# Attention block, feed-forward block and residual graph layers on 128 nodes

A Trainium2 kernel in raw Bass, and a series of changes to it. Each change is traced through the code, then its result is given.

SP streams twenty-one weight groups into a ring of four `raw` slots. ACT rounds each chunk into a high part, and Pool or DVE subtracts to make the low part, in rings of five; `w_hi_ready`, `w_lo_pool` and `w_lo_dve` count the chunks. PE forms each weight product from high and low parts in PSUM banks `R` and `U`, and it also transposes activations into `T`, turns the attention probabilities and counts edges from one-hot rows. DVE and ACT read the banks out, while Pool prepares `rstd`, the adjacency matrices and the residual term `res`. Every engine runs its own straight program, ordered against the others only by semaphores whose waits name absolute counts.

## The inputs

The reference program's inputs, by name, type and shape:

~~~text
x: float32 [128, 512]
src: int32 [2176]
dst: int32 [2176]
L0_gnn_ln1_w: float32 [512]
L0_gnn_ln1_b: float32 [512]
L0_gnn_w_in: float32 [1536, 512]
L0_gnn_b_in: float32 [1536]
L0_gnn_w_out: float32 [512, 512]
L0_gnn_b_out: float32 [512]
L0_gnn_ln2_w: float32 [512]
L0_gnn_ln2_b: float32 [512]
L0_gnn_w1: float32 [2048, 512]
L0_gnn_b1: float32 [2048]
L0_gnn_w2: float32 [512, 2048]
L0_gnn_b2: float32 [512]
L1_gnn_W_self: float32 [512, 512]
L1_gnn_W_neigh: float32 [512, 512]
L1_gnn_bias: float32 [512]
L1_gnn_gamma: float32 [512]
L1_gnn_beta: float32 [512]
L2_gnn_W1: float32 [512, 512]
L2_gnn_b1: float32 [512]
L2_gnn_Ws: float32 [4, 512, 512]
L2_gnn_bs: float32 [4, 512]
L2_gnn_eps: float32 [5]
L3_gnn_W_gcn: float32 [512, 512]
L3_gnn_b_gcn: float32 [512]
L3_gnn_W_dense: float32 [512, 512]
L3_gnn_b_dense: float32 [512]
~~~

## The kernel

This version passes the check below. Parts that the changes do not touch are left out, as marked.

~~~python
from contextlib import ExitStack
import concourse.bass as bass
from concourse import mybir
ALU = mybir.AluOpType
ACT = mybir.ActivationFunctionType
F32 = mybir.dt.float32
F32R = mybir.dt.float32r
BF16 = mybir.dt.bfloat16
I32 = mybir.dt.int32
AX_X = mybir.AxisListType.X
P = 128
D = 512
C = D // P
HALF = D // 2
HEADS = 8
DH = D // HEADS
FF = 4 * D
EDGES = 2 * 1024 + P
EC = EDGES // P
GIN = 5
LN_EPS = 1e-5
NEG = 1e9
WARM = {"start": 10, "ln2": 10, "x1": 8, "x2": 18, "x3": 11}
RAW_RING = 4
SPLIT_RING = 5
GROUPS = (["q", "k", "v", "out"] + [f"up{j}" for j in range(4)] + [f"down{j}" for j in range(4)]
          + ["self", "neigh"] + [f"gin{i}" for i in range(GIN)] + ["gcn", "dense"])
G = {name: i for i, name in enumerate(GROUPS)}
PIECES = {"q": 4, "k": 2, "v": 2, "out": 2}
COLS = [("ln1_w", C), ("ln1_b", C), ("b_q", C), ("b_k", C), ("b_up", FF // P)]
COL = {}
for _name, _n in COLS:
    COL[_name] = sum(n for m, n in COLS[:[m for m, _ in COLS].index(_name)])
NCOL = sum(n for _, n in COLS)
ROWS = ["b_v", "b_out", "ln2_w", "ln2_b", "b_down", "gamma", "beta", "b_dense"]
ROW = {name: i for i, name in enumerate(ROWS)}
BK = 64
LO_AT = BK // 2
BIAS = ["l1"] + [f"gin{i}" for i in range(GIN)] + ["gcn", "dense"]
NB = len(BIAS)
LO_ON_POOL = {name: (0, 1) for name in GROUPS}
LO_ON_POOL["v"] = (0, 1, 2, 3)
LO_ON_POOL["out"] = (0, 1, 2)
def lo_count(name, on_pool, upto=C):
    return sum((k in LO_ON_POOL[g]) == on_pool for g in GROUPS[:G[name] + 1]
               for k in range(upto if g == name else C))
HEAD_ORDER = [0, 2, 1, 3, 4, 6, 5, 7]
LN1, LN2, LNX1, LNH, LNX2, LNX3, LNX4 = range(7)
(T_LN1, T_Q, T_K, T_O, T_LN2, T_UP, T_X1, T_GIN, T_X3, T_AGG) = (1, 2, 3, 4, 5, 6, 10, 11, 16, 17)
HI_FILLS = [T_LN1, T_O, T_LN2, T_X1, *range(T_GIN, T_GIN + GIN), T_X3, T_AGG]
(R_OUT, R_DOWN, R_L1, R_GIN, R_GCN, R_DENSE) = (1, 2, 3, 4, 9, 10)
def residual_gnn(nc, x, edges, cols, rows, bias_rows, eps, weights, out):
    with ExitStack() as ctx:
        def sb(name, shape, dt=F32):
            return ctx.enter_context(nc.sbuf_tensor(name, shape, dt))
        def sem(name):
            return ctx.enter_context(nc.semaphore(name))
        bank = [ctx.enter_context(nc.psum_tensor(f"bank{i}", [P, 512], F32)) for i in range(8)]
        T, R, U = bank[0:2], bank[2:4], bank[4:8]
# ... lines 60 to 101 left out
        with ExitStack() as attention:
            def tmp(name, shape, dt=F32):
                return attention.enter_context(nc.sbuf_tensor(name, shape, dt))
# ... lines 105 to 194 left out
        def hi(name):
            return w_hi[:, G[name] % SPLIT_RING]
        def lo(name):
            return w_lo[:, G[name] % SPLIT_RING]
        def raw_of(name):
            return raw[:, G[name] % RAW_RING]
        def loaded(name, c):
            return w_in[(name, c * PIECES.get(name, 1) // C)], 16
        def lo_made(name, c):
            on_pool = c in LO_ON_POOL[name]
            return (w_lo_pool if on_pool else w_lo_dve), lo_count(name, on_pool, c + 1)
        def two(t):
            return t[:, 0:HALF].rearrange("p (c n) -> p c n", c=2)
        def col(name, c):
            return col_sb[:, COL[name] + c:COL[name] + c + 1]
        def row(name, h=None):
            i = ROW[name]
            return row_sb[:, i, :] if h is None else row_sb[:, i, h * HALF:(h + 1) * HALF]
        def half(t, h):
            return t[:, h * HALF:(h + 1) * HALF]
        def chunk(t, c):
            return t[:, c * P:(c + 1) * P]
# ... lines 217 to 223 left out
        def _(sp):
            sp.dma_start(x_sb[:, :], x).then_inc(x_in, 16)
            for i, name in enumerate(GROUPS):
                if i >= RAW_RING:
                    before = GROUPS[i - RAW_RING]
                    sp.wait_ge(w_lo_pool, lo_count(before, True))
                    sp.wait_ge(w_lo_dve, lo_count(before, False))
                n = PIECES.get(name, 1)
                for p in range(n):
                    cs = slice(p * C // n, (p + 1) * C // n)
                    sp.dma_start(raw[:, i % RAW_RING, cs, :], weights[i, :, cs, :]).then_inc(w_in[(name, p)], 16)
                if name == "v":
                    sp.dma_start(row_sb[:, 0:2, :], rows[0:2, :].partition_broadcast(P)).then_inc(rows_in, 16)
                    sp.dma_start(eps_sb[:, :], eps.partition_broadcast(P)).then_inc(eps_in, 16)
                    sp.wait_ge(bias_zero, 1)
                    for at in (0, LO_AT):
                        sp.dma_start(bias_raw[at:at + NB, :], bias_rows).then_inc(bias_in, 16)
                if name == "out":
                    sp.dma_start(row_sb[:, 2:4, :], rows[2:4, :].partition_broadcast(P)).then_inc(ln2_rows_in, 16)
                if name == "up3":
                    sp.dma_start(row_sb[:, 4:, :], rows[4:, :].partition_broadcast(P)).then_inc(late_rows_in, 16)
            for h in range(2):
                sp.wait_ge(normed, 2 * 5 + h + 1)
                sp.dma_start(half(out, h), half(res, h)).then_inc(out_done, 16)
            sp.wait_ge(out_done, 32)
        @block.gpsimd
        def _(pool):
            done = [0]
            def link(ins):
                done[0] += 1
                ins.then_inc(pool_step, 1)
                pool.wait_ge(pool_step, done[0])
            def rsqrt_of_variance(i):
                pool.wait_ge(var_ready, i + 1)
                pool.tensor_tensor(rstd[:, i:i + 1], mv[:, i, 1:2], minus_half[:, :], ALU.pow)\
                    .then_inc(rstd_ready, 1)
            def split_lo(name, cs=range(C)):
                for c in (c for c in LO_ON_POOL[name] if c in cs):
                    pool.wait_ge(w_hi_ready, C * G[name] + c + 1)
                    pool.tensor_tensor(lo(name)[:, c, :], raw_of(name)[:, c, :], hi(name)[:, c, :].bitcast(F32),
                                       ALU.subtract).then_inc(w_lo_pool, 1)
            pool.memset(ones[:, :], 1.0).then_inc(ones_ready, 1)
            pool.memset(minus_half[:, :], -0.5)
            link(pool.memset(ident[:, :], 0.0))
            pool.affine_select(out=ident[:, :], in_=ident[:, :], compare_op=ALU.not_equal, fill=1.0, base=0,
                               pattern=[[-1, P]], channel_multiplier=1).then_inc(ident_ready, 1)
            pool.iota(iota[:, :], pattern=[[1, P]], base=0, channel_multiplier=0,
                      allow_small_or_imprecise_dtypes=True).then_inc(iota_ready, 1)
            pool.memset(bias_raw[:, :], 0.0).then_inc(bias_zero, 1)
            pool.memset(v_sb[:, :, DH:], 1.0).then_inc(v_ones_ready, 1)
            rsqrt_of_variance(LN1)
            split_lo("q")
            split_lo("k")
            split_lo("v")
            pool.wait_ge(x_in, 16)
            pool.wait_ge(rows_in, 16)
            pool.tensor_tensor(res[:, :], x_sb[:, :], row("b_out"), ALU.add).then_inc(res_ready, 1)
            split_lo("out")
            pool.wait_ge(deg_ready, 1)
            link(pool.tensor_tensor(dinv[:, :], deg[:, P:P + 1], minus_half[:, :], ALU.pow))
            pool.wait_ge(ident_ready, 1)
            pool.tensor_scalar(dinv_diag[:, :], ident[:, :], dinv[:, :], None, ALU.mult).then_inc(diag_ready, 1)
            split_lo("up0")
            split_lo("up1", [0])
            rsqrt_of_variance(LN2)
            split_lo("up1", [1])
            split_lo("up2")
            split_lo("up3")
            split_lo("down0")
            pool.wait_ge(late_rows_in, 16)
            for h in range(2):
                pool.wait_ge(rows_out[h], R_OUT)
            link(pool.tensor_tensor(res[:, :], x_sb[:, :], row("b_down"), ALU.add))
            pool.tensor_tensor(res[:, :], res[:, :], a_sb[:, :], ALU.add).then_inc(res_ready, 1)
            split_lo("down1")
            pool.wait_ge(eps_in, 16)
            link(pool.tensor_tensor(gin_adj[:, :, :], ident[:, :].unsqueeze(1).broadcast_to([P, GIN, P]),
                                    eps_sb[:, :].unsqueeze(2).broadcast_to([P, GIN, P]), ALU.mult))
            split_lo("down2")
            pool.wait_ge(count_ready, 1)
            pool.tensor_tensor(gin_adj[:, :, :], gin_adj[:, :, :],
                               count_i[:, :].unsqueeze(1).broadcast_to([P, GIN, P]), ALU.add)\
                .then_inc(gin_adj_ready, 1)
            split_lo("down3")
            link(pool.tensor_tensor(count[:, :], count_i[:, :], ident[:, :], ALU.subtract))
            pool.wait_ge(rdeg_ready, 1)
            pool.tensor_tensor(mean_adj[:, :], count[:, :], rdeg[:, :], ALU.mult).then_inc(mean_ready, 1)
            split_lo("self")
            rsqrt_of_variance(LNX1)
            split_lo("neigh")
            pool.wait_ge(normed, 2 * 2 + 2)
            pool.tensor_tensor(res[:, :], x1[:, :], row("beta"), ALU.add).then_inc(res_ready, 1)
            split_lo("gin0")
            split_lo("gin1")
            rsqrt_of_variance(LNH)
            rsqrt_of_variance(LNX2)
            split_lo("gin2")
            split_lo("gin3")
            link(pool.tensor_scalar(gcn_adj[:, :], count_i[:, :], dinv[:, :], None, ALU.mult))
            pool.wait_ge(dinv_row_ready, 1)
            pool.tensor_tensor(gcn_adj[:, :], gcn_adj[:, :], dinv_row[:, :], ALU.mult).then_inc(gcn_adj_ready, 1)
            split_lo("gin4")
            split_lo("gcn")
            split_lo("dense")
            rsqrt_of_variance(LNX3)
            pool.wait_ge(normed, 2 * 4 + 2)
            pool.tensor_tensor(res[:, :], xn[:, :], row("b_dense"), ALU.add).then_inc(res_ready, 1)
            rsqrt_of_variance(LNX4)
        @block.scalar
        def _(act):
# ... lines 334 to 336 left out
            def split_hi(name, cs):
                i = G[name]
                if cs[0] == 0 and i >= SPLIT_RING:
                    act.wait_ge(*group_used[GROUPS[i - SPLIT_RING]])
                act.wait_ge(*loaded(name, cs[-1]))
                lo_c, hi_c = cs[0], cs[-1] + 1
                act.activation(hi(name)[:, lo_c:hi_c, :], raw_of(name)[:, lo_c:hi_c, :], ACT.Copy)\
                    .then_inc(w_hi_ready, len(cs))
            def split_hi_group(name):
                split_hi(name, [0, 1])
                split_hi(name, [2, 3])
            def turned_hi_parts(n, scale=None, bias=None, halves=range(2)):
                for h in halves:
                    act.wait_ge(turned_full[h], n)
                    if bias is None:
                        ins = act.activation(xT_hi[:, 2 * h:2 * h + 2, :], two(T[h]), ACT.Copy)
                    else:
                        for c in range(2):
                            ins = act.activation(xT_hi[:, 2 * h + c, :], chunk(T[h], c), ACT.Identity,
                                                 bias=bias(2 * h + c), scale=scale(2 * h + c))
                    ins.then_inc(turned_hi[h], 1)
            def heads_turned(n, dst, bias):
                act.wait_ge(turned_full[0], n)
                for c in range(2):
                    ins = act.activation(dst[:, c, :], chunk(T[0], c), ACT.Identity, bias=bias(c))
                ins.then_inc(turned_out[0], 1)
            split_hi("q", [0])
            split_hi("q", [1])
            act.wait_ge(cols_in, 16)
            turned_hi_parts(T_LN1, lambda c: col("ln1_w", c), lambda c: col("ln1_b", c), halves=[0])
            split_hi("q", [2])
            split_hi("q", [3])
            split_hi_group("k")
            act.wait_ge(proj_full, 1)
            act.activation(q_sb[:, :], U[0][:, :], ACT.Copy).then_inc(q_rows, 1)
            split_hi("v", [0, 1])
            act.wait_ge(proj_full, 2)
            act.activation(k_sb[:, :], U[1][:, :], ACT.Copy).then_inc(k_rows, 1)
            heads_turned(T_Q, qT, lambda c: col("b_q", c))
            heads_turned(T_K, kT, lambda c: col("b_k", c))
            split_hi("v", [2, 3])
            split_hi_group("out")
            for i, h in enumerate(HEAD_ORDER):
                act.wait_ge(masked_ready, i + 1)
                act.activation(prob[:, h, :], masked[:, h, :], ACT.Exp, bias=neg_max[:, h:h + 1], scale=-1.0)\
                    .then_inc(prob_ready, 1)
            split_hi_group("up0")
            turned_hi_parts(T_O, halves=[1])
            split_hi_group("up1")
            split_hi_group("up2")
            split_hi_group("up3")
            turned_hi_parts(T_LN2, halves=[1])
            act.wait_ge(bias_in, 32)
            act.activation(bias_hl[:, :], bias_raw[:, :], ACT.Copy).then_inc(bias_hi_ready, 1)
            def up_to_sbuf(j):
                act.wait_ge(up_full, j + 1)
                if j >= 2:
                    act.wait_ge(turned_full[1], T_UP + j - 2)
                act.activation(up[:, j % 2, :], U[j][:, :], ACT.Copy).then_inc(up_rows, 1)
            def up_turned(j):
                act.wait_ge(turned_full[0], T_UP + j)
                if j >= 2:
                    act.wait_ge(up_ready, j - 1)
                for c in range(2):
                    ins = act.activation(up_act[:, j % 2, c, :], chunk(T[0], c), ACT.Relu, bias=col("b_up", C * j + c))
                ins.then_inc(turned_out[0], 1)
            def rows_to_h(r, function):
                for h in range(2):
                    act.wait_ge(rows_full[h], r)
                    act.activation(half(h_sb, h), R[h][:, 0:HALF], function).then_inc(rows_out[h], 1)
            up_to_sbuf(0)
            split_hi_group("down0")
# ... lines 409 to 421 left out
            for h in range(2):
                act.wait_ge(neigh_full, h + 1)
                act.activation(nT_hi[:, 2 * h:2 * h + 2, :], two(U[h]), ACT.Copy).then_inc(neigh_hi[h], 1)
            split_hi_group("gin0")
            split_hi_group("gin1")
# ... lines 427 to 433 left out
            for h in range(2):
                act.wait_ge(rows_out[h], R_GIN + GIN - 1)
                act.activation(half(a_sb, h), half(h_sb, h), ACT.Relu).then_inc(lse_ready, 1)
            act.wait_ge(max_ready, 1)
            act.wait_ge(lse_ready, 2)
            act.activation(a_sb[:, :], a_sb[:, :], ACT.Exp, bias=lsm[:, 0:1], accum_out=lsm[:, 1:2])\
                .then_inc(lse_ready, 1)
            act.wait_ge(lse_ready, 3)
            act.activation(lsm[:, 2:3], lsm[:, 1:2], ACT.Ln).then_inc(lse_ready, 1)
            act.wait_ge(lse_ready, 4)
            act.activation(lsm[:, 3:4], lsm[:, 2:3], ACT.Identity, bias=lsm[:, 0:1], scale=-1.0)\
                .then_inc(lse_ready, 1)
            act.wait_ge(lse_ready, 5)
            act.wait_ge(var_ready, LNX3 + 1)
            act.activation(half(xn, 1), half(xn, 1), ACT.Identity, bias=lsm[:, 3:4]).then_inc(shifted, 1)
            turned_hi_parts(T_X3)
            rows_to_h(R_GCN, ACT.Copy)
            turned_hi_parts(T_AGG)
        @block.tensor
        def _(pe):
            def turn(n, src, ready, first, between=None):
                for h in range(2):
                    pe.wait_ge(ready, first + h)
                    if n > 1:
                        pe.wait_ge(turned_out[h], n - 1)
                    for c in range(2):
                        ins = pe.transpose(chunk(T[h], c), chunk(src, 2 * h + c), ident[:, :])
                    ins.then_inc(turned_full[h], 1)
                    if h == 0 and between is not None:
                        between()
            def aggregate(n, src, adj, ready, first, bias=None, then=None):
                for h in range(2):
                    pe.wait_ge(turned_out[h], n - 1)
                    for c in range(2):
                        if bias is not None:
                            pe.matmul(chunk(T[h], c), bias_raw[0:NB, (2 * h + c) * P:(2 * h + c + 1) * P],
                                      pick[0:NB, BIAS.index(bias), :].bitcast(F32), start=True, stop=False)
                        if c == 0:
                            pe.wait_ge(ready[h], first[h])
                        ins = pe.matmul(chunk(T[h], c), chunk(src, 2 * h + c), adj, start=bias is None, stop=True)
                    ins.then_inc(turned_full[h], 1)
                    if then is not None:
                        then(h)
            def weights_there(name, c):
                pe.wait_ge(w_hi_ready, C * G[name] + c + 1)
                pe.wait_ge(*lo_made(name, c))
            def product(out, name, cols, x_hi, x_lo, start=True, stop=True, hi_there=None, lo_there=None):
                for c in range(C):
                    if hi_there is not None:
                        hi_there(c)
                        weights_there(name, c)
                    pe.matmul(out, x_hi[:, c, :], hi(name)[:, c, cols], start=(start and c == 0), stop=False)
                    pe.matmul(out, x_hi[:, c, :], lo(name)[:, c, cols], start=False, stop=False)
                for c in range(C):
                    if lo_there is not None:
                        lo_there(c)
                    ins = pe.matmul(out, x_lo[:, c, :], hi(name)[:, c, cols], start=False, stop=(stop and c == C - 1))
                return ins
            def turned_there(n):
                def hi_there(c):
                    if c % 2 == 0:
                        pe.wait_ge(turned_hi[c // 2], HI_FILLS.index(n) + 1)
                def lo_there(c):
                    if c % 2 == 0:
                        pe.wait_ge(turned_out[c // 2], n)
                return hi_there, lo_there
            def bias_row(name, r, h):
                pe.wait_ge(rows_out[h], r - 1)
                pe.matmul(R[h][:, 0:HALF], pick[:, BIAS.index(name), :], bias_hl[:, h * HALF:(h + 1) * HALF],
                          start=True, stop=False)
            def row_halves(name, x_hi, x_lo, order, there, r=None, start=(), full=True, into=R):
                hi_there, lo_there = there
                seen_hi, seen_lo = set(), set()
                for h, cs in order:
                    if h in start and cs[0] == 0 and r > 1:
                        pe.wait_ge(rows_out[h], r - 1)
                    at = slice(h * HALF, (h + 1) * HALF)
                    for c in cs:
                        if c not in seen_hi:
                            seen_hi.add(c)
                            hi_there(c)
                            weights_there(name, c)
                        pe.matmul(into[h][:, 0:HALF], x_hi[:, c, :], hi(name)[:, c, at],
                                  start=h in start and c == 0, stop=False)
                        pe.matmul(into[h][:, 0:HALF], x_hi[:, c, :], lo(name)[:, c, at], start=False, stop=False)
                    for c in cs:
                        if c not in seen_lo:
                            seen_lo.add(c)
                            lo_there(c)
                        ins = pe.matmul(into[h][:, 0:HALF], x_lo[:, c, :], hi(name)[:, c, at], start=False,
                                        stop=full and c == C - 1)
                    if full and cs[-1] == C - 1:
                        ins.then_inc(rows_full[h], 1)
            EVEN = [(0, (0, 1)), (1, (0, 1)), (0, (2, 3)), (1, (2, 3))]
            APART = [(0, (0, 1)), (1, (0,)), (0, (2, 3)), (1, (1, 2, 3))]
            def project_hi(i, name, cs):
                hi_there, lo_there = turned_there(T_LN1)
                for c in cs:
                    if i == 0:
                        hi_there(c)
                    pe.wait_ge(w_hi_ready, C * G[name] + c + 1)
                    pe.matmul(U[i][:, :], xT_hi[:, c, :], hi(name)[:, c, :], start=(c == 0), stop=False)
                for c in (sorted(cs, key=lambda c: c < 2) if i == 0 else cs):
                    if i == 0:
                        lo_there(c)
                    pe.matmul(U[i][:, :], xT_lo[:, c, :], hi(name)[:, c, :], start=False, stop=False)
            def project_lo(i, name):
                for c in range(C):
                    pe.wait_ge(*lo_made(name, c))
                    ins = pe.matmul(U[i][:, :], xT_hi[:, c, :], lo(name)[:, c, :], start=False, stop=(c == C - 1))
                ins.then_inc(proj_full, 1)
            def keep_warm(n):
                for _ in range(n):
                    pe.matmul(T[0][:, HALF:HALF + P], ones[:, :], ones[:, :], start=True, stop=True)
            def turn_rows(n, src, ready):
                pe.wait_ge(ready, 1)
                for h in range(2):
                    pe.wait_ge(turned_out[h], n - 1)
                    for c in range(2):
                        ins = pe.transpose(chunk(T[h], c), chunk(src, 2 * h + c), ident[:, :])
                    ins.then_inc(turned_full[h], 1)
# ... lines 555 to 566 left out
            def count_edges(es):
                for e in es:
                    pe.wait_ge(src_ready, e + 1)
                    pe.wait_ge(dst_ready, e + 1)
                    ins = pe.matmul(U[3][:, 0:P], hot_src[:, e, :], hot_dst[:, e, :], start=False, stop=(e == EC - 1))
                return ins
            pe.wait_ge(ident_b_ready, 1)
            pe.matmul(U[3][:, 0:P], ident_b[:, :], ident_b[:, :], start=True, stop=False)
            count_edges(range(0, 4))
            score_bank = [R[0], R[1], U[0], U[1]]
            for h in range(HEADS):
                if h % 4 == 0:
                    pe.wait_ge(turned_out[h // 4], T_K)
                at_row = (h % 2) * DH
                b = score_bank[2 * (h // 4) + h % 2]
                at = (h % 4) // 2
                ins = pe.matmul(b[:, at * P:(at + 1) * P], qT[at_row:at_row + DH, h // 2, :],
                                kT[at_row:at_row + DH, h // 2, :], start=True, stop=True)
                if h % 4 >= 2:
                    ins.then_inc(scores_full, 1)
            count_edges(range(4, EC)).then_inc(count_full, 1)
            project_hi(2, "v", range(2, C))
            pe.wait_ge(count_ready, 1)
            pe.wait_ge(ones_ready, 1)
            pe.matmul(U[3][:, 0:P], ones[:, :], count_i[:, :], start=True, stop=True)
            pe.matmul(U[3][:, P:P + 1], count_i[:, :], ones[:, 0:1], start=True, stop=True).then_inc(deg_full, 1)
            project_lo(2, "v")
            prob_bank = [R[0], R[1], U[3], T[0]]
            def turn_prob(i):
                if i == 2:
                    pe.wait_ge(deg_ready, 1)
                pe.wait_ge(prob_ready, 2 * i + 2)
                for k in range(2):
                    ins = pe.transpose(chunk(prob_bank[i], k), prob[:, HEAD_ORDER[2 * i + k], :], ident[:, :])
                ins.then_inc(probT_full, 1)
            def attend(i):
                pe.wait_ge(probT_ready, i + 1)
                for h in HEAD_ORDER[2 * i:2 * i + 2]:
                    at = (h % 4) * (DH + 1)
                    ins = pe.matmul(U[h // 4][:, at:at + DH + 1], probT[:, h, :], v_sb[:, h, :], start=True, stop=True)
                if i % 2:
                    ins.then_inc(o_full, 1)
            turn_prob(0)
            turn_prob(1)
            turn_prob(2)
            turn_prob(3)
            pe.wait_ge(v_ready, 1)
            pe.wait_ge(v_ones_ready, 1)
            attend(0)
            attend(1)
            attend(2)
            attend(3)
            def residual_of_attention():
                pe.wait_ge(res_ready, 1)
                pe.matmul(R[1][:, 0:HALF], ident[:, :], half(res, 1), start=True, stop=False)
            turn(T_O, o_sb, o_ready, 1, between=residual_of_attention)
            row_halves("out", xT_hi, xT_lo, APART, turned_there(T_O), r=R_OUT, start=[0])
            keep_warm(WARM["ln2"])
            pe.wait_ge(diag_ready, 1)
            pe.matmul(U[3][:, 0:P], ones[:, :], dinv_diag[:, :], start=True, stop=True).then_inc(dinv_full, 1)
            turn(T_LN2, xn, normed, 3)
            def up_block(j):
                hi_there, lo_there = turned_there(T_LN2)
                if j == 3:
                    pe.wait_ge(dinv_row_ready, 1)
                product(U[j][:, :], f"up{j}", slice(0, D), xT_hi, xT_lo, hi_there=hi_there, lo_there=lo_there)\
                    .then_inc(up_full, 1)
            def turn_up(j):
                pe.wait_ge(up_rows, j + 1)
                for h in range(2):
                    pe.wait_ge(turned_out[h], T_UP + j - 1)
                    for c in range(2):
                        ins = pe.transpose(chunk(T[h], c), up[:, j % 2, (2 * h + c) * P:(2 * h + c + 1) * P], ident[:, :])
                    ins.then_inc(turned_full[h], 1)
            def down_block(j):
                def hi_there(c):
                    if c == 0:
                        pe.wait_ge(up_hi, j + 1)
                def lo_there(c):
                    if c == 0:
                        pe.wait_ge(up_ready, j + 1)
# ... lines 648 to 670 left out
            keep_warm(WARM["x1"])
            pe.wait_ge(bias_ready, 1)
            for h in range(2):
                bias_row("l1", R_L1, h)
# ... lines 675 to 681 left out
            def neigh_hi_there(c):
                if c % 2 == 0:
                    pe.wait_ge(neigh_hi[c // 2], 1)
            def neigh_lo_there(c):
                if c % 2 == 0:
                    pe.wait_ge(neigh_out[c // 2], 1)
# ... lines 688 to 704 left out
        def _(dve):
            done = [0]
            first_half = [0]
            def mark(ins):
                done[0] += 1
                ins.then_inc(dve_step, 1)
            def link(ins):
                mark(ins)
                dve.wait_ge(dve_step, done[0])
            def stats(i, h, src):
                mark(dve.bn_stats(stat[:, i, h, :], src))
                if h == 0:
                    first_half[0] = done[0]
            def take_epsilon(i):
                dve.wait_ge(dve_step, first_half[0])
                mark(dve.tensor_scalar(stat[:, i, 0, 2:3], stat[:, i, 0, 2:3], LN_EPS * D, None, ALU.add))
            def mean_and_variance(i):
                dve.wait_ge(dve_step, done[0])
                dve.bn_aggr(mv[:, i, :], stat[:, i, :, :].rearrange("p a b -> p (a b)")).then_inc(var_ready, 1)
                dve.wait_ge(var_ready, i + 1)
            def mean_and_rstd(i):
                mean_and_variance(i)
                dve.wait_ge(rstd_ready, i + 1)
            def apply(i, src, dst, before_second=None):
                for h in range(2):
                    if h == 1 and before_second is not None:
                        dve.wait_ge(*before_second)
                    dve.tensor_scalar(half(dst, h), src[h], mv[:, i, 0:1], rstd[:, i:i + 1],
                                      ALU.subtract, ALU.mult).then_inc(normed, 1)
            def split_lo(name, cs=range(C)):
                for c in cs:
                    if c not in LO_ON_POOL[name]:
                        dve.wait_ge(w_hi_ready, C * G[name] + c + 1)
                        dve.tensor_tensor(lo(name)[:, c, :], raw_of(name)[:, c, :], hi(name)[:, c, :].bitcast(F32),
                                          ALU.subtract).then_inc(w_lo_dve, 1)
            def turned_lo_parts(n, first_hi=False):
                if first_hi:
                    dve.wait_ge(turned_full[0], n)
                    dve.tensor_copy(xT_hi[:, 0:2, :], two(T[0])).then_inc(turned_hi[0], 1)
                for h in range(2):
                    dve.wait_ge(turned_full[h], n)
                    dve.wait_ge(turned_hi[h], HI_FILLS.index(n) + 1)
                    dve.tensor_tensor(xT_lo[:, 2 * h:2 * h + 2, :], two(T[h]),
                                      xT_hi[:, 2 * h:2 * h + 2, :].bitcast(F32), ALU.subtract)\
                        .then_inc(turned_out[h], 1)
            def turned_affine_parts(n, scale, bias):
                for h in (1, 0):
# ... lines 752 to 762 left out
                    dve.tensor_tensor(xT_lo[:, pair, :], xT[:, pair, :], xT_hi[:, pair, :].bitcast(F32),
                                      ALU.subtract).then_inc(turned_out[h], 1)
            def heads_turned(n, dst, bias):
                dve.wait_ge(turned_full[1], n)
                for c in range(2, 4):
                    ins = dve.tensor_scalar(dst[:, c, :], chunk(T[1], c - 2), bias(c), None, ALU.add)
                ins.then_inc(turned_out[1], 1)
            mark(dve.memset(zeros[:, :], 0.0))
            mark(dve.memset(minus_one[:, :], -1.0))
            dve.wait_ge(ident_ready, 1)
            dve.tensor_copy(ident_b[:, :], ident[:, :]).then_inc(ident_b_ready, 1)
            dve.tensor_tensor(pick[:, :, :], ident[0:BK, 0:NB].unsqueeze(2).broadcast_to([BK, NB, P]),
                              ident[0:BK, LO_AT:LO_AT + NB].unsqueeze(2).broadcast_to([BK, NB, P]), ALU.add)\
                .then_inc(pick_ready, 1)
            dve.wait_ge(x_in, 16)
            for h in range(2):
                stats(LN1, h, half(x_sb, h))
# ... lines 780 to 784 left out
            dve.wait_ge(iota_ready, 1)
            def one_hot(dst, at, es, ready):
                for e in es:
                    dve.tensor_scalar(dst[:, e, :], iota[:, :], edge_f[:, at + e:at + e + 1], None,
                                      ALU.is_equal).then_inc(ready, 1)
            one_hot(hot_src, 0, range(0, 4), src_ready)
            dve.wait_ge(cols_in, 16)
# ... lines 792 to 805 left out
            for i, h in enumerate(HEAD_ORDER):
# ... lines 807 to 811 left out
                dve.tensor_tensor_reduce(masked[:, h, :], chunk(score_bank[i // 2], i % 2), mask[:, :],
                                         -(DH ** -0.5), 3.0e38, ALU.add, ALU.min,
                                         neg_max[:, h:h + 1]).then_inc(masked_ready, 1)
            prob_bank = [R[0], R[1], U[3], T[0]]
            def probT_to_sbuf(i):
                dve.wait_ge(probT_full, i + 1)
                h = HEAD_ORDER[2 * i]
                dve.tensor_copy(probT[:, h:h + 3:2, :], two(prob_bank[i])).then_inc(probT_ready, 1)
            def normalise_o(g):
                dve.wait_ge(o_full, g + 1)
                heads = U[g][:, 0:4 * (DH + 1)].rearrange("p (h d) -> p h d", h=4)
                link(dve.reciprocal(rsum[:, 4 * g:4 * g + 4], heads[:, :, DH]))
                dve.tensor_tensor(half(o_sb, g).rearrange("p (h d) -> p h d", h=4), heads[:, :, 0:DH],
                                  rsum[:, 4 * g:4 * g + 4].unsqueeze(2).broadcast_to([P, 4, DH]),
                                  ALU.mult).then_inc(o_ready, 1)
            dve.wait_ge(proj_full, 3)
            dve.wait_ge(rows_in, 16)
            dve.tensor_tensor(v_sb[:, :, 0:DH], U[2][:, :].rearrange("p (h d) -> p h d", h=HEADS),
                              row("b_v").rearrange("p (h d) -> p h d", h=HEADS), ALU.add).then_inc(v_ready, 1)
            probT_to_sbuf(0)
            probT_to_sbuf(1)
            probT_to_sbuf(2)
            probT_to_sbuf(3)
            split_lo("out")
            normalise_o(0)
            normalise_o(1)
            turned_lo_parts(T_O, first_hi=True)
            split_lo("up0")
            dve.wait_ge(res_ready, 1)
            dve.wait_ge(rows_full[0], R_OUT)
            dve.tensor_tensor(half(a_sb, 0), R[0][:, 0:HALF], half(res, 0), ALU.add).then_inc(rows_out[0], 1)
            dve.wait_ge(rows_out[0], R_OUT)
            stats(LN2, 0, half(a_sb, 0))
            dve.wait_ge(rows_full[1], R_OUT)
            stats(LN2, 1, R[1][:, 0:HALF])
            take_epsilon(LN2)
            mean_and_variance(LN2)
            for h, a_half in enumerate([half(a_sb, 0), R[1][:, 0:HALF]]):
                dve.wait_ge(ln2_rows_in, 16)
                mark(dve.scalar_tensor_tensor(half(xn, h), a_half, mv[:, LN2, 0:1], row("ln2_w", h),
                                              ALU.subtract, ALU.mult))
            dve.wait_ge(dve_step, done[0])
            dve.wait_ge(rstd_ready, LN2 + 1)
            for h in range(2):
                dve.scalar_tensor_tensor(half(xn, h), half(xn, h), rstd[:, LN2:LN2 + 1], row("ln2_b", h),
                                         ALU.mult, ALU.add).then_inc(normed, 1)
            turned_lo_parts(T_LN2, first_hi=True)
            split_lo("up1")
            dve.tensor_copy(half(a_sb, 1), R[1][:, 0:HALF]).then_inc(rows_out[1], 1)
            dve.wait_ge(dinv_full, 1)
            dve.tensor_copy(dinv_row[:, :], U[3][:, 0:P]).then_inc(dinv_row_ready, 1)
# ... lines 863 to 882 left out
            up_turned(1)
            dve.wait_ge(bias_hi_ready, 1)
            dve.tensor_tensor(bias_hl[LO_AT:, :], bias_raw[LO_AT:, :], bias_hl[LO_AT:, :].bitcast(F32), ALU.subtract)\
                .then_inc(bias_ready, 1)
            split_lo("down2")
            up_turned(2)
            split_lo("down3")
            up_turned(3)
            split_lo("self")
            dve.wait_ge(res_ready, 2)
            for h in range(2):
                dve.wait_ge(rows_full[h], R_DOWN)
                dve.tensor_tensor(half(x1, h), R[h][:, 0:HALF], half(res, h), ALU.add).then_inc(rows_out[h], 1)
                dve.wait_ge(rows_out[h], R_DOWN)
                stats(LNX1, h, half(x1, h))
# ... lines 898 to 902 left out
            for h in range(2):
                dve.wait_ge(neigh_hi[h], 1)
                dve.tensor_tensor(nT_lo[:, 2 * h:2 * h + 2, :], two(U[h]), nT_hi[:, 2 * h:2 * h + 2, :].bitcast(F32),
                                  ALU.subtract).then_inc(neigh_out[h], 1)
            split_lo("neigh")
            split_lo("gin0")
# ... lines 909 to 913 left out
            mean_and_variance(LNH)
            dve.wait_ge(res_ready, 3)
            for h in range(2):
                dve.scalar_tensor_tensor(half(xn, h), R[h][:, 0:HALF], mv[:, LNH, 0:1], row("gamma", h),
                                         ALU.subtract, ALU.mult).then_inc(rows_out[h], 1)
            dve.wait_ge(rstd_ready, LNH + 1)
            for h in range(2):
# ... lines 921 to 933 left out
            for h in range(2):
                dve.wait_ge(rows_full[h], R_GIN + GIN - 1)
                dve.tensor_tensor_reduce(half(h_sb, h), R[h][:, 0:HALF], zeros[:, :], 1.0, 0.0,
                                         ALU.add, ALU.max, half_max[:, h:h + 1]).then_inc(rows_out[h], 1)
                dve.wait_ge(rows_out[h], R_GIN + GIN - 1)
                if h == 1:
# ... lines 940 to 955 left out
            turned_lo_parts(T_AGG)
            dve.wait_ge(res_ready, 4)
            dve.wait_ge(rows_full[0], R_DENSE)
            link(dve.tensor_tensor(half(res, 0), U[0][:, 0:HALF], half(res, 0), ALU.add))
# ... lines 960 to 965 left out
def kernel(**inputs):
# ... lines 967 to 994 left out
    args = [nc.dram_tensor(k, v.shape, mybir.dt.from_np(v.dtype), kind="ExternalInput").ap()
            for k, v in arrays.items()]
    result = nc.dram_tensor("out_x", (P, D), F32, kind="ExternalOutput").ap()
# ... lines 998 to 1001 left out
~~~

## The check

Each version is built for the chip and then run in the instruction-level simulator with its race detector on. The run must end, and the outputs must be finite and agree with the reference within bounds. A version can fail by a data race (a PSUM bank conflict among them), a semaphore race, a deadlock, NaN or inf, wrong values, a read of memory that it has not written, or a refusal by the build. The simulator fills memory that was never written with NaN and refuses most reads of bytes that still belong to an earlier tile.

## Change 1, to the kernel above

~~~diff
--- before.py
+++ after.py
@@ -40,7 +40,7 @@
 NB = len(BIAS)
 LO_ON_POOL = {name: (0, 1) for name in GROUPS}
 LO_ON_POOL["v"] = (0, 1, 2, 3)
-LO_ON_POOL["out"] = (0, 1, 2)
+LO_ON_POOL["out"] = (0, 1, 2, 3)
 def lo_count(name, on_pool, upto=C):
     return sum((k in LO_ON_POOL[g]) == on_pool for g in GROUPS[:G[name] + 1]
                for k in range(upto if g == name else C))
@@ -451,7 +451,7 @@
             turned_hi_parts(T_AGG)
         @block.tensor
         def _(pe):
-            def turn(n, src, ready, first, between=None):
+            def turn(n, src, ready, first):
                 for h in range(2):
                     pe.wait_ge(ready, first + h)
                     if n > 1:
@@ -459,8 +459,6 @@
                     for c in range(2):
                         ins = pe.transpose(chunk(T[h], c), chunk(src, 2 * h + c), ident[:, :])
                     ins.then_inc(turned_full[h], 1)
-                    if h == 0 and between is not None:
-                        between()
             def aggregate(n, src, adj, ready, first, bias=None, then=None):
                 for h in range(2):
                     pe.wait_ge(turned_out[h], n - 1)
@@ -586,15 +584,17 @@
                     ins.then_inc(scores_full, 1)
             count_edges(range(4, EC)).then_inc(count_full, 1)
             project_hi(2, "v", range(2, C))
+            project_lo(2, "v")
             pe.wait_ge(count_ready, 1)
             pe.wait_ge(ones_ready, 1)
             pe.matmul(U[3][:, 0:P], ones[:, :], count_i[:, :], start=True, stop=True)
             pe.matmul(U[3][:, P:P + 1], count_i[:, :], ones[:, 0:1], start=True, stop=True).then_inc(deg_full, 1)
-            project_lo(2, "v")
             prob_bank = [R[0], R[1], U[3], T[0]]
             def turn_prob(i):
                 if i == 2:
                     pe.wait_ge(deg_ready, 1)
+                if i == 3:
+                    pe.wait_ge(v_ready, 1)
                 pe.wait_ge(prob_ready, 2 * i + 2)
                 for k in range(2):
                     ins = pe.transpose(chunk(prob_bank[i], k), prob[:, HEAD_ORDER[2 * i + k], :], ident[:, :])
@@ -609,17 +609,16 @@
             turn_prob(0)
             turn_prob(1)
             turn_prob(2)
-            turn_prob(3)
             pe.wait_ge(v_ready, 1)
             pe.wait_ge(v_ones_ready, 1)
             attend(0)
             attend(1)
             attend(2)
             attend(3)
-            def residual_of_attention():
-                pe.wait_ge(res_ready, 1)
-                pe.matmul(R[1][:, 0:HALF], ident[:, :], half(res, 1), start=True, stop=False)
-            turn(T_O, o_sb, o_ready, 1, between=residual_of_attention)
+            pe.wait_ge(res_ready, 1)
+            pe.wait_ge(pick_ready, 1)
+            pe.matmul(R[1][:, 0:HALF], ident[:, :], half(res, 1), start=True, stop=False)
+            turn(T_O, o_sb, o_ready, 1)
             row_halves("out", xT_hi, xT_lo, APART, turned_there(T_O), r=R_OUT, start=[0])
             keep_warm(WARM["ln2"])
             pe.wait_ge(diag_ready, 1)
@@ -824,15 +823,14 @@
                 dve.tensor_tensor(half(o_sb, g).rearrange("p (h d) -> p h d", h=4), heads[:, :, 0:DH],
                                   rsum[:, 4 * g:4 * g + 4].unsqueeze(2).broadcast_to([P, 4, DH]),
                                   ALU.mult).then_inc(o_ready, 1)
+            probT_to_sbuf(0)
+            probT_to_sbuf(1)
             dve.wait_ge(proj_full, 3)
             dve.wait_ge(rows_in, 16)
             dve.tensor_tensor(v_sb[:, :, 0:DH], U[2][:, :].rearrange("p (h d) -> p h d", h=HEADS),
                               row("b_v").rearrange("p (h d) -> p h d", h=HEADS), ALU.add).then_inc(v_ready, 1)
-            probT_to_sbuf(0)
-            probT_to_sbuf(1)
             probT_to_sbuf(2)
             probT_to_sbuf(3)
-            split_lo("out")
             normalise_o(0)
             normalise_o(1)
             turned_lo_parts(T_O, first_hi=True)
~~~

The change gives all of `out`'s low-part splitting to Pool, reorders the `v` projection and `probT` copies, takes out the `turn_prob(3)` call, adds a `v_ready` wait inside `turn_prob`, and issues the residual matmul before `turn(T_O, ...)`. Two things are to be checked: whether `probT_full` reaches every count that `probT_to_sbuf` waits for, and whether `R[1]` has been read out before the residual matmul overwrites it.

`turn_prob` ends in `ins.then_inc(probT_full, 1)`, one increment per call. PE now calls `turn_prob(0)`, `turn_prob(1)` and `turn_prob(2)`, so the count ends at 3, and the new wait under `if i == 3:` is never issued. DVE still calls `probT_to_sbuf(3)`, which waits for `probT_full` of `i + 1` = 4.

DVE stops there with `probT_ready` at 3. PE passes `attend(2)` and parks in `attend(3)`, which needs `probT_ready` of 4. `turn(T_O, o_sb, o_ready, 1)` stands behind it, so ACT, after `split_hi_group("up0")`, waits in `turned_hi_parts(T_O, halves=[1])`. Pool then waits in `split_lo("up1", [0])` for `w_hi_ready` of 4 * 5 + 1 = 21, which ACT's next call would give. No engine can move.

`R[1]` holds probability pair 1. `attend(1)` holds PE until `probT_ready` is 2, the count raised by the DVE copy out of `R[1]`, and the residual matmul comes later in PE order. That place is ordered, but PE never gets to the matmul.

Verdict: it deadlocks.

Result: the version deadlocked.

~~~text
DeadlockException: Deadlock detected!
simulate(): machine quiescent with 29 timeline(s) still parked — deadlock:
  core 0 I-1611: parked on SemWait { wait: SyncWait { sync_type: semaphore, id: 186, ant_name: Some("probT_full"), wait_mode: sem_ge_imm, wait_value: Some(4), wait_reg: None }, receive_overhead_ns: 7 }
  core 0 I-1613: parked on DeviceAcquire { device: Engine { engine: DVE, component: WAIT_STAGE }, role: OTHER, parts: DeviceParts { mask: 65535, mode: 0 } }
  core 0 I-1615: parked on DeviceAcquire { device: Engine { engine: DVE, component: WAIT_STAGE }, role: OTHER, parts: DeviceParts { mask: 65535, mode: 0 } }
  core 0 I-1617: parked on DeviceAcquire { device: Engine { engine: DVE, component: WAIT_STAGE }, role: OTHER, parts: DeviceParts { mask: 65535, mode: 0 } }
[cut]
~~~

## Change 2, to the kernel above

~~~diff
--- before.py
+++ after.py
@@ -40,7 +40,7 @@
 NB = len(BIAS)
 LO_ON_POOL = {name: (0, 1) for name in GROUPS}
 LO_ON_POOL["v"] = (0, 1, 2, 3)
-LO_ON_POOL["out"] = (0, 1, 2)
+LO_ON_POOL["out"] = (0, 1, 2, 3)
 def lo_count(name, on_pool, upto=C):
     return sum((k in LO_ON_POOL[g]) == on_pool for g in GROUPS[:G[name] + 1]
                for k in range(upto if g == name else C))
@@ -274,27 +274,26 @@
             rsqrt_of_variance(LN1)
             split_lo("q")
             split_lo("k")
+            pool.wait_ge(bias_hi_ready, 1)
+            pool.wait_ge(w_lo_pool, lo_count("k", True))
+            pool.tensor_tensor(bias_hl[LO_AT:, :], bias_raw[LO_AT:, :], bias_hl[LO_AT:, :].bitcast(F32), ALU.subtract)\
+                .then_inc(bias_ready, 1)
+            pool.wait_ge(bias_ready, 1)
             split_lo("v")
-            pool.wait_ge(x_in, 16)
-            pool.wait_ge(rows_in, 16)
-            pool.tensor_tensor(res[:, :], x_sb[:, :], row("b_out"), ALU.add).then_inc(res_ready, 1)
             split_lo("out")
+            split_lo("up0")
+            rsqrt_of_variance(LN2)
+            split_lo("up1")
             pool.wait_ge(deg_ready, 1)
             link(pool.tensor_tensor(dinv[:, :], deg[:, P:P + 1], minus_half[:, :], ALU.pow))
             pool.wait_ge(ident_ready, 1)
             pool.tensor_scalar(dinv_diag[:, :], ident[:, :], dinv[:, :], None, ALU.mult).then_inc(diag_ready, 1)
-            split_lo("up0")
-            split_lo("up1", [0])
-            rsqrt_of_variance(LN2)
-            split_lo("up1", [1])
             split_lo("up2")
             split_lo("up3")
             split_lo("down0")
-            pool.wait_ge(late_rows_in, 16)
             for h in range(2):
                 pool.wait_ge(rows_out[h], R_OUT)
-            link(pool.tensor_tensor(res[:, :], x_sb[:, :], row("b_down"), ALU.add))
-            pool.tensor_tensor(res[:, :], res[:, :], a_sb[:, :], ALU.add).then_inc(res_ready, 1)
+            pool.tensor_tensor(res[:, :], x_sb[:, :], a_sb[:, :], ALU.add).then_inc(res_ready, 1)
             split_lo("down1")
             pool.wait_ge(eps_in, 16)
             link(pool.tensor_tensor(gin_adj[:, :, :], ident[:, :].unsqueeze(1).broadcast_to([P, GIN, P]),
@@ -311,6 +310,7 @@
             split_lo("self")
             rsqrt_of_variance(LNX1)
             split_lo("neigh")
+            pool.wait_ge(late_rows_in, 16)
             pool.wait_ge(normed, 2 * 2 + 2)
             pool.tensor_tensor(res[:, :], x1[:, :], row("beta"), ALU.add).then_inc(res_ready, 1)
             split_lo("gin0")
@@ -367,6 +367,8 @@
             split_hi("q", [2])
             split_hi("q", [3])
             split_hi_group("k")
+            act.wait_ge(bias_in, 32)
+            act.activation(bias_hl[:, :], bias_raw[:, :], ACT.Copy).then_inc(bias_hi_ready, 1)
             act.wait_ge(proj_full, 1)
             act.activation(q_sb[:, :], U[0][:, :], ACT.Copy).then_inc(q_rows, 1)
             split_hi("v", [0, 1])
@@ -451,7 +453,7 @@
             turned_hi_parts(T_AGG)
         @block.tensor
         def _(pe):
-            def turn(n, src, ready, first, between=None):
+            def turn(n, src, ready, first):
                 for h in range(2):
                     pe.wait_ge(ready, first + h)
                     if n > 1:
@@ -459,8 +461,6 @@
                     for c in range(2):
                         ins = pe.transpose(chunk(T[h], c), chunk(src, 2 * h + c), ident[:, :])
                     ins.then_inc(turned_full[h], 1)
-                    if h == 0 and between is not None:
-                        between()
             def aggregate(n, src, adj, ready, first, bias=None, then=None):
                 for h in range(2):
                     pe.wait_ge(turned_out[h], n - 1)
@@ -586,11 +586,11 @@
                     ins.then_inc(scores_full, 1)
             count_edges(range(4, EC)).then_inc(count_full, 1)
             project_hi(2, "v", range(2, C))
+            project_lo(2, "v")
             pe.wait_ge(count_ready, 1)
             pe.wait_ge(ones_ready, 1)
             pe.matmul(U[3][:, 0:P], ones[:, :], count_i[:, :], start=True, stop=True)
             pe.matmul(U[3][:, P:P + 1], count_i[:, :], ones[:, 0:1], start=True, stop=True).then_inc(deg_full, 1)
-            project_lo(2, "v")
             prob_bank = [R[0], R[1], U[3], T[0]]
             def turn_prob(i):
                 if i == 2:
@@ -616,10 +616,10 @@
             attend(1)
             attend(2)
             attend(3)
-            def residual_of_attention():
-                pe.wait_ge(res_ready, 1)
-                pe.matmul(R[1][:, 0:HALF], ident[:, :], half(res, 1), start=True, stop=False)
-            turn(T_O, o_sb, o_ready, 1, between=residual_of_attention)
+            pe.wait_ge(res_ready, 1)
+            pe.wait_ge(pick_ready, 1)
+            pe.matmul(R[1][:, 0:HALF], ident[:, :], half(res, 1), start=True, stop=False)
+            turn(T_O, o_sb, o_ready, 1)
             row_halves("out", xT_hi, xT_lo, APART, turned_there(T_O), r=R_OUT, start=[0])
             keep_warm(WARM["ln2"])
             pe.wait_ge(diag_ready, 1)
@@ -824,15 +824,14 @@
                 dve.tensor_tensor(half(o_sb, g).rearrange("p (h d) -> p h d", h=4), heads[:, :, 0:DH],
                                   rsum[:, 4 * g:4 * g + 4].unsqueeze(2).broadcast_to([P, 4, DH]),
                                   ALU.mult).then_inc(o_ready, 1)
+            probT_to_sbuf(0)
+            probT_to_sbuf(1)
             dve.wait_ge(proj_full, 3)
             dve.wait_ge(rows_in, 16)
             dve.tensor_tensor(v_sb[:, :, 0:DH], U[2][:, :].rearrange("p (h d) -> p h d", h=HEADS),
                               row("b_v").rearrange("p (h d) -> p h d", h=HEADS), ALU.add).then_inc(v_ready, 1)
-            probT_to_sbuf(0)
-            probT_to_sbuf(1)
             probT_to_sbuf(2)
             probT_to_sbuf(3)
-            split_lo("out")
             normalise_o(0)
             normalise_o(1)
             turned_lo_parts(T_O, first_hi=True)
~~~

The change moves `out`'s last low part to Pool, adds earlier `bias_hl` work on ACT and Pool, removes Pool's `b_out` and `b_down` additions, and reorders attention work on PE and DVE. Two things are to be checked: whether `res_ready` can reach 1 without Pool's wait on `rows_out` depending on it, and whether every write of `bias_hl` is ordered against its readers by `bias_hi_ready` and `bias_ready`.

Pool's first `then_inc(res_ready, 1)` is now on the addition of `x_sb` and `a_sb`. Ahead of it in Pool order stand `rsqrt_of_variance(LN2)`, which waits for `var_ready` of 2, and the `rows_out[h]` waits for `R_OUT`. DVE gives the second `var_ready` in `mean_and_variance(LN2)`, after `turned_lo_parts(T_O, first_hi=True)`, whose first wait is `turned_full[0]` of `T_O` = 4. PE gives that count in `turn(T_O, o_sb, o_ready, 1)`, which now follows `pe.wait_ge(res_ready, 1)`.

The circle is closed: Pool waits for DVE, DVE for PE, and PE for Pool with `res_ready` at 0. The `rows_out` waits would close it again, since `R_OUT` results follow the same PE wait. Pool's increments also total 3, while DVE later waits for `res_ready` of 4.

The guard on `bias_hl` is weakened too. ACT's old Copy remains and rewrites all rows after Pool has already raised `bias_ready`, so PE's `pe.wait_ge(bias_ready, 1)` by itself no longer orders its reads against that rewrite. It stands behind ACT's `turned_hi_parts(T_O, halves=[1])`, so the deadlock comes first.

Verdict: it deadlocks.

Result: the version deadlocked.

~~~text
DeadlockException: Deadlock detected!
simulate(): machine quiescent with 11 timeline(s) still parked — deadlock:
  Core 0: PL waits for DVE, DVE waits for PE, PE waits for PL.
  Core 0: PL is stuck at I-173 (TensorTensor, kernel.py:258): var_ready (Sem160) is 1 and must be >= 2. DVE I-1646 (BNStatsAggregate, kernel.py:723) would add 1, but comes 12 instructions after I-1625, where DVE is stuck; 5 more instructions would add to it.
  Core 0: DVE is stuck at I-1625 (TensorCopy, kernel.py:743): turned_full0 (Sem163) is 3 and must be >= 4. PE I-713 (Matmult, kernel.py:462) would add 1, but comes 4 instructions after I-708, where PE is stuck; 13 more instructions would add to it.
[cut]
~~~

## Change 3, to the kernel above

~~~diff
--- before.py
+++ after.py
@@ -828,11 +828,8 @@
             dve.wait_ge(rows_in, 16)
             dve.tensor_tensor(v_sb[:, :, 0:DH], U[2][:, :].rearrange("p (h d) -> p h d", h=HEADS),
                               row("b_v").rearrange("p (h d) -> p h d", h=HEADS), ALU.add).then_inc(v_ready, 1)
-            probT_to_sbuf(0)
-            probT_to_sbuf(1)
             probT_to_sbuf(2)
             probT_to_sbuf(3)
-            split_lo("out")
             normalise_o(0)
             normalise_o(1)
             turned_lo_parts(T_O, first_hi=True)
~~~

The change takes the calls `probT_to_sbuf(0)`, `probT_to_sbuf(1)` and `split_lo("out")` out of the DVE program and leaves the other engines as they were. Two things are to be checked: whether `probT_ready` reaches each count that `attend` waits for with the matching heads of `probT` written, and whether every chunk of `lo("out")` is produced and counted in `w_lo_pool` or `w_lo_dve`.

`attend(i)` waits for `probT_ready` of `i + 1`, and each `probT_to_sbuf` call adds 1 whichever pair it copies. The first call left is `probT_to_sbuf(2)`: it waits for `probT_full` of 3, which PE supplies by `turn_prob(2)`, takes `HEAD_ORDER[4]` = 4, and writes heads 4 and 6. `probT_ready` becomes 1.

That count releases `attend(0)`, whose heads are `HEAD_ORDER[0:2]`, that is 0 and 2. Filling them was the work of the deleted `probT_to_sbuf(0)`. The matmul takes `probT[:, 0, :]` as its operand from memory never written, and the simulator refuses the read; a chip would multiply stale bytes. Behind it, `probT_ready` ends at 2 while `attend(2)` needs 3, a deadlock that PE would meet only after the bad read.

`lo("out")` is damaged too. `LO_ON_POOL["out"]` is `(0, 1, 2)`, so chunk 3 belonged to the deleted DVE call. `lo_made("out", 3)` asks for `w_lo_dve` of 5, a count that `split_lo("up0")` would supply for a different chunk. PE uses that chunk in `row_halves("out", ...)`, after all `attend` calls.

Verdict: it reads memory that it has not written, or goes out of bounds.

Result: the version read memory that it had not written, or went out of bounds.

~~~text
RuntimeError: Attempt to read data for sbuf tensor probT (id: 59) accessed memory that's uninitialized
~~~

## Change 4, to the kernel above

~~~diff
--- before.py
+++ after.py
@@ -40,7 +40,7 @@
 NB = len(BIAS)
 LO_ON_POOL = {name: (0, 1) for name in GROUPS}
 LO_ON_POOL["v"] = (0, 1, 2, 3)
-LO_ON_POOL["out"] = (0, 1, 2)
+LO_ON_POOL["out"] = (0, 1, 2, 3)
 def lo_count(name, on_pool, upto=C):
     return sum((k in LO_ON_POOL[g]) == on_pool for g in GROUPS[:G[name] + 1]
                for k in range(upto if g == name else C))
@@ -451,7 +451,7 @@
             turned_hi_parts(T_AGG)
         @block.tensor
         def _(pe):
-            def turn(n, src, ready, first, between=None):
+            def turn(n, src, ready, first):
                 for h in range(2):
                     pe.wait_ge(ready, first + h)
                     if n > 1:
@@ -459,8 +459,6 @@
                     for c in range(2):
                         ins = pe.transpose(chunk(T[h], c), chunk(src, 2 * h + c), ident[:, :])
                     ins.then_inc(turned_full[h], 1)
-                    if h == 0 and between is not None:
-                        between()
             def aggregate(n, src, adj, ready, first, bias=None, then=None):
                 for h in range(2):
                     pe.wait_ge(turned_out[h], n - 1)
@@ -586,11 +584,11 @@
                     ins.then_inc(scores_full, 1)
             count_edges(range(4, EC)).then_inc(count_full, 1)
             project_hi(2, "v", range(2, C))
+            project_lo(2, "v")
             pe.wait_ge(count_ready, 1)
             pe.wait_ge(ones_ready, 1)
             pe.matmul(U[3][:, 0:P], ones[:, :], count_i[:, :], start=True, stop=True)
             pe.matmul(U[3][:, P:P + 1], count_i[:, :], ones[:, 0:1], start=True, stop=True).then_inc(deg_full, 1)
-            project_lo(2, "v")
             prob_bank = [R[0], R[1], U[3], T[0]]
             def turn_prob(i):
                 if i == 2:
@@ -616,10 +614,10 @@
             attend(1)
             attend(2)
             attend(3)
-            def residual_of_attention():
-                pe.wait_ge(res_ready, 1)
-                pe.matmul(R[1][:, 0:HALF], ident[:, :], half(res, 1), start=True, stop=False)
-            turn(T_O, o_sb, o_ready, 1, between=residual_of_attention)
+            pe.wait_ge(res_ready, 1)
+            pe.wait_ge(pick_ready, 1)
+            pe.matmul(R[1][:, 0:HALF], ident[:, :], half(res, 1), start=True, stop=False)
+            turn(T_O, o_sb, o_ready, 1)
             row_halves("out", xT_hi, xT_lo, APART, turned_there(T_O), r=R_OUT, start=[0])
             keep_warm(WARM["ln2"])
             pe.wait_ge(diag_ready, 1)
@@ -824,15 +822,14 @@
                 dve.tensor_tensor(half(o_sb, g).rearrange("p (h d) -> p h d", h=4), heads[:, :, 0:DH],
                                   rsum[:, 4 * g:4 * g + 4].unsqueeze(2).broadcast_to([P, 4, DH]),
                                   ALU.mult).then_inc(o_ready, 1)
+            probT_to_sbuf(0)
+            probT_to_sbuf(1)
             dve.wait_ge(proj_full, 3)
             dve.wait_ge(rows_in, 16)
             dve.tensor_tensor(v_sb[:, :, 0:DH], U[2][:, :].rearrange("p (h d) -> p h d", h=HEADS),
                               row("b_v").rearrange("p (h d) -> p h d", h=HEADS), ALU.add).then_inc(v_ready, 1)
-            probT_to_sbuf(0)
-            probT_to_sbuf(1)
             probT_to_sbuf(2)
             probT_to_sbuf(3)
-            split_lo("out")
             normalise_o(0)
             normalise_o(1)
             turned_lo_parts(T_O, first_hi=True)
~~~

The change gives all of `out`'s low-part splitting to Pool, runs `project_lo(2, "v")` before the degree matmuls, copies the first two `probT` pairs before `v_sb` is formed, and issues the residual matmul before `turn(T_O, ...)`. Two things are to be checked: whether `R[1]` has been read out before the residual matmul overwrites it, and whether the reordered PE and DVE waits on `proj_full`, `deg_full` and `probT_full` form no cycle.

`R[1]` receives probability pair 1 from `turn_prob(1)`, and `probT_to_sbuf(1)` copies it out and raises `probT_ready` to 2. `attend(1)` holds PE until that count, and the residual matmul follows `attend(3)`, so the bank has been read. `turn(T_O, ...)` writes only `T`, and `row_halves("out", ...)` has `start=[0]`, so half 1 accumulates onto the residual. `res_ready` of 1 comes from Pool's `b_out` addition, ahead of its `deg_ready` wait.

`project_lo(2, "v")` needs `w_lo_pool` up to 2 + 2 + 4 = 8. `project_hi(2, "v", range(2, C))` has already awaited `w_hi_ready` of 12, so Pool can finish `split_lo("v")` without `deg_full`. The moved DVE copies need `probT_full` of 1 and 2, which PE raises before its `deg_ready` wait and without `v_ready`. `proj_full` of 3 is raised earlier still, and PE waits for `v_ready` only after `turn_prob(3)`. No cycle forms.

Low parts through `out` now count 12 on Pool and 4 on DVE, and `lo_count` gives the same numbers to SP and PE.

Verdict: it passes the check.

Result: the version passed the check.
